# A change to a kernel

A Trainium2 kernel in raw Bass. Each change is traced through the code before it is run; then its result is given, and at the end why.

## The inputs

From the reference program:

~~~python
kernel_name = 'mk_gnn_resnorm_d4_gnn_r64_986ae4'
~~~

The reference program's inputs, by name, type and shape:

~~~text
x: float32 [100000, 64]
src: int32 [50000]
dst: int32 [50000]
edge_attr_8: float32 [50000, 8]
edge_type_8: int32 [50000]
edge_weight: float32 [50000]
L0_gnn_basis1: float32 [4, 64, 64]
L0_gnn_coeff1: float32 [8, 4]
L0_gnn_loop_w1: float32 [64, 64]
L0_gnn_bias1: float32 [64]
L0_gnn_basis2: float32 [4, 64, 64]
L0_gnn_coeff2: float32 [8, 4]
L0_gnn_loop_w2: float32 [64, 64]
L0_gnn_bias2: float32 [64]
L1_gnn_pp_W: float32 [64, 64]
L1_gnn_pp_b: float32 [64]
L1_gnn_pi_W1: float32 [128, 64]
L1_gnn_pi_b1: float32 [64]
L1_gnn_pi_W2: float32 [64, 512]
L1_gnn_ii_W: float32 [64, 64]
L1_gnn_ii_b: float32 [64]
L2_gnn_We0: float32 [64, 129]
L2_gnn_be0: float32 [64]
L2_gnn_Wn0: float32 [64, 128]
L2_gnn_bn0: float32 [64]
L2_gnn_We1: float32 [64, 129]
L2_gnn_be1: float32 [64]
L2_gnn_Wn1: float32 [64, 128]
L2_gnn_bn1: float32 [64]
L2_gnn_We2: float32 [64, 129]
L2_gnn_be2: float32 [64]
L2_gnn_Wn2: float32 [64, 128]
L2_gnn_bn2: float32 [64]
L3_gnn_W: float32 [8, 64, 64]
~~~

## The kernel

This version passes the check below. Parts that the changes do not touch are left out, as marked.

~~~python
from collections import namedtuple
from contextlib import ExitStack
import concourse.bass as bass
from concourse import mybir
F32 = mybir.dt.float32
BF16 = mybir.dt.bfloat16
I32 = mybir.dt.int32
ALU = mybir.AluOpType
ACT = mybir.ActivationFunctionType
AX = mybir.AxisListType
P = 128
D = 64
G = 4
W = G * P
K = 16
R = 8
NB = 4
SLOTS = 4
EPS = 1e-5
SLOPE = 0.01
SEED = 6
Group = namedtuple("Group", "n s i")
def build(nc, a, out):
    N = a["x"].shape[0]
    E = a["src"].shape[0]
    Q = -(-E // (2 * W)) * 2
    T = Q * G
# ... lines 28 to 30 left out
    CH = P * K
    FULL = N // CH
    TAILP = (N - FULL * CH) // K
    assert FULL * CH + TAILP * K == N
    CHUNKS = FULL + (TAILP > 0)
# ... lines 36 to 38 left out
    with ctx:
# ... lines 40 to 43 left out
        def dram(name, rows, cols=D):
            return nc.dram_tensor(name, [rows, cols], F32, kind="Internal").ap()
        base1 = dram("base1", N + W)
        base2 = dram("base2", N + W)
        base3 = dram("base3", N + W)
        mlp1 = dram("mlp1", N + W)
        mlp2 = dram("mlp2", N + W)
        mlp3 = dram("mlp3", N + W)
        base4 = dram("base4", N + W)
        p1 = dram("p1", N)
        x2 = dram("x2", N)
        x3 = dram("x3", N)
        rows_dst = dram("rows_dst", T, P)
        rows_src = dram("rows_src", T, P)
        ident = sb("ident", [P, P])
        epst = sb("epst", [P, 1])
        zero = sb("zero", [P, G, D])
        loop1 = sb("loop1", [P, P])
        loop2 = sb("loop2", [P, P])
        ppw = sb("ppw", [P, P])
        wna = [sb(f"wna{l}", [P, P]) for l in range(3)]
# ... lines 65 to 67 left out
        bas1 = sb("bas1", [P, NB, D])
        bas2 = sb("bas2", [P, NB, D])
# ... lines 70 to 75 left out
        bias = {n: sb("b_" + n, [P, D]) for n in names}
# ... lines 77 to 86 left out
        key = {"dst": sb("key_dst", [P, T]), "src": sb("key_src", [P, T])}
        ends = sb("ends", [P, Q, 2, G], I32)
        target = {"dst": sb("target_dst", [P, T], I32), "src": sb("target_src", [P, T], I32)}
        gap = {"dst": sb("gap_dst", [P, T]), "src": sb("gap_src", [P, T])}
# ... lines 91 to 93 left out
        coef1 = sb("coef1", [P, T, NB])
        coef2 = sb("coef2", [P, T, NB])
        coef3 = sb("coef3", [P, T, R])
        rows = [sb(f"rows{s}", [P, W]) for s in range(2)]
        rows2 = [sb(f"rows2{s}", [P, W]) for s in range(2)]
        ramp = sb("ramp", [P, W])
        gidx = [sb(f"gidx{s}", [P, 2, G], I32) for s in range(2)]
        sidx = [sb(f"sidx{s}", [P, G], I32) for s in range(2)]
        X = [sb(f"X{s}", [P, G, 2, D]) for s in range(2)]
        X1 = [x.rearrange("p k e d -> p (k e) d")[:, 0:G, :] for x in X]
        same = [sb(f"same{s}", [P, G, W]) for s in range(2)]
        cnt = [sb(f"cnt{s}", [P, 2, G]) for s in range(2)]
        same_b = [sb(f"same_b{s}", [P, G, W], BF16) for s in range(2)]
        XT = sb("XT", [P, W])
        hidT = sb("hidT", [D, W])
# ... lines 109 to 114 left out
        sums = [sb(f"sums{s}", [P, G, D]) for s in range(2)]
        big = [sb(f"big{s}", [P, 2 * K * D]) for s in range(2)]
# ... lines 117 to 121 left out
        terms = big[0].rearrange("p (k c) -> p k c", k=G)
# ... lines 123 to 126 left out
        sq = [big[s][:, K * D:2 * K * D] for s in range(2)]
        o1 = [sb(f"o1_{s}", [P, K, D]) for s in range(2)] + [
            x.rearrange("p k w -> p (k w)").bitcast(F32).rearrange("p (k d) -> p k d", d=D) for x in same_b]
# ... lines 130 to 163 stand in the diff
        ]
        def sem(name):
            return ctx.enter_context(nc.semaphore(name))
        class Count:
            def __init__(self, name, start):
                self.sem, self.at, self.total = sem(name), [], start
        counts = {}
        def counted(name, start=SEED):
            counts[name] = Count(name, start)
            return counts[name]
        loaded = [counted(f"loaded{s}", 0) for s in range(SLOTS)]
        stored = [counted(f"stored{s}", 0) for s in range(SLOTS)]
        rows2_in = [counted(f"rows2_in{s}", 0) for s in range(2)]
        rows_in = [counted(f"rows_in{s}", 0) for s in range(2)]
        gidx_in = [counted(f"gidx_in{s}", 0) for s in range(2)]
# ... lines 179 to 185 stand in the diff
                    "weighted", "reduced", "msg_biased", "msg_made", "high_made", "rest_made", "mid_made",
                    "parts_made", "msg_moved", "ranked", "flagged", "gap_taken", "target_made", "edge_term", "edge_biased", "hid_summed", "sumT_ready", "sumT_moved", "sum_ready", "sum_moved"]
        c = {n: counted(n) for n in per_item}
        pool_past = sem("pool_past")
# ... lines 190 to 192 left out
        for q in passes:
            for x in counts.values():
                x.at.append(x.total)
            if q["kind"] == "node":
# ... lines 197 to 200 left out
                used = {"none": [], "leaky": ["activated"],
# ... lines 202 to 205 left out
                used = used + (["transposed", "moved", "multiplied", "biased"] if does_mm(q) else [])
                used = used + (["completed"] if q["add"] else []) + (["doubled", "tanhed"] if q["tanh"] else [])
                for n in used:
                    c[n].total += CHUNKS
            else:
                ends_of = 1 if q["kind"] == "rel" else 2
# ... lines 212 to 218 left out
                used = ["compared", "x_used", "sum_ready", "sum_moved"] + (["activated"] if q["act"] else [])
# ... lines 220 to 222 left out
                if q["kind"] in ("pair", "mlp"):
                    used += ["hid_ready"]
                if q["kind"] == "pair":
                    used += ["hid_moved", "msg_biased", "msg_made"]
# ... lines 227 to 236 stand in the diff
        def item(name, i, n):
            return c[name].at[i] + n
# ... lines 239 to 241 left out
        cleared = sem("cleared")
# ... lines 243 to 281 left out
        def chunk_rows(t, at, parts):
            if isinstance(at, int):
                return t[at * CH:at * CH + parts * K, :].rearrange("(p k) d -> p k d", k=K)
            return t[bass.ds(at * CH, CH), :].rearrange("(p k) d -> p k d", k=K)
        def behind(g, lag, count=Q):
# ... lines 287 to 293 stand in the diff
                do(Group(n, n % 2, n // 2))
            with eng.Fori(0, loops) as i:
                for s in range(2):
                    do(Group(i * 2 + peel + s, s, i + peel // 2))
            for n in range(peel + 2 * loops, count + lag):
                do(Group(n, n % 2, n // 2))
        def pairs(eng, lag, do):
            steps(eng, lag, do, PAIRS, FULL // 2)
        def before(g, lag=0):
            g = behind(g, lag, PAIRS)
            if g is None:
                return []
            out = [(g.n * 2 + h, 2 * g.s + h, P, g.i) for h in range(2)]
# ... lines 307 to 312 stand in the diff
            for dst, src in setup_loads:
                sp.dma_start(dst, src).then_inc(setup_in, 16)
            n = 0
            for j, name in enumerate(("dst", "src")):
                sp.wait_ge(rows_made, j + 1)
                for k in range(TB):
                    m = min(P, T - k * P)
                    sp.dma_start((rows_dst, rows_src)[j][k * P:k * P + m, :], rowblk[0:m, k, :]).then_inc(rows_out, 16)
# ... lines 321 to 330 stand in the diff
                        for ch, s, parts, _ in before(g):
                            sp.wait_ge(c[last].sem, item(last, n, ch - SLOTS + 1))
                            sp.dma_start(in1[s][0:parts, :, :], chunk_rows(q["src"], ch, parts)
# ... lines 334 to 338 left out
                else:
                    table = rows_dst if q["by"] == "dst" else rows_src
                    tgt = target[q["by"]]
# ... lines 342 to 368 stand in the diff
            nc.gpsimd.memset(ident[:, :], 0.0).then_inc(made, 1)
            nc.gpsimd.memset(ramp[:, :], 1.0).then_inc(made, 1)
# ... lines 371 to 375 left out
            nc.gpsimd.affine_select(out=ramp, in_=ramp, compare_op=ALU.is_gt, fill=0.0, base=W - P,
                                    pattern=[[-1, W]], channel_multiplier=1).then_inc(made, 1)
            nc.gpsimd.iota(spare, pattern=[[0, Q], [P, G]], base=N, channel_multiplier=1).then_inc(made, 1)
            for t, x in spare_writes:
                pool.dma_start(t[N:N + W, :].rearrange("(p k) d -> p k d", k=G), zero[:, :, :]).then_inc(x.sem, 16)
            for n, q in enumerate(passes):
                if q["kind"] == "node":
# ... lines 383 to 386 left out
                    def store(g, q=q, n=n, ready=ready, buf=buf):
                        for ch, s, parts, _ in before(g):
                            for t, o in q["outs"]:
                                pool.wait_ge(c[ready[o]].sem, item(ready[o], n, ch + 1))
                                pool.sem_inc(pool_past, 1)
                                pool.dma_start(chunk_rows(t, ch, parts), buf[o][s][0:parts, :, :]
                                               ).then_inc(stored[s].sem, 16)
                    pairs(pool, 0, store)
# ... lines 395 to 412 stand in the diff
                        pool.wait_ge(sidx_in[g.s].sem, sidx_in[g.s].at[n] + 16 * (g.i + 1))
# ... lines 414 to 419 stand in the diff
                                in_=sums[g.s][:, k, :], in_offset=None, compute_op=ALU.add,
# ... lines 421 to 438 stand in the diff
        def bc_k(t, k):
            return t.unsqueeze(1).to_broadcast([P, k, D])
        @block.vector
        def _(dve):
            vec = nc.vector
            for name in by_dve:
                dve.sem_inc(c[name].sem, SEED)
# ... lines 446 to 455 left out
            dve.sem_inc(cleared, 1)
# ... lines 457 to 464 left out
            link(vec.tensor_scalar(pad, key["dst"], float(N), None, ALU.is_ge))
# ... lines 466 to 492 left out
            dve.sem_inc(turned, 1)
            dve.wait_ge(product, 4)
            link(vec.tensor_copy(fold.rearrange("p b d -> p (b d)"), mm[1][0:D, 0:R * D]))
            for j, name in enumerate(("dst", "src")):
# ... lines 497 to 502 left out
                dve.sem_inc(rows_made, 1)
            dve.sem_inc(setup_done, 1)
            for n, q in enumerate(passes):
                def after(name, cnt_, n=n):
                    dve.wait_ge(c[name].sem, item(name, n, cnt_))
                def sig(ins, name):
                    ins.then_inc(c[name].sem, 1)
                if q["kind"] == "node":
# ... lines 511 to 516 stand in the diff
                        group = before(g)
                        def arrived(s, i):
                            dve.wait_ge(loaded[s].sem, loaded[s].at[n] + 16 * n_in * (i + 1))
                        def free(s, i):
                            dve.wait_ge(stored[s].sem, stored[s].at[n] + 16 * len(q["outs"]) * i)
# ... lines 522 to 540 left out
                                sig(vec.tensor_reduce(stat[s][:, 0, :], in1[s][:, :, :], AX.X, ALU.add), "summed")
# ... lines 542 to 583 left out
                else:
# ... lines 585 to 589 left out
                    def compare(g, tok=tok, q=q, matrix=matrix):
                        dve.wait_ge(rows_in[g.s].sem, rows_in[g.s].at[n] + 16 * (g.i + 1))
                        after("sumT_ready" if q["kind"] == "mlp" else "sum_ready", g.n - 1)
                        for k in range(G):
                            last = vec.tensor_scalar(matrix[g.s][:, k, :], rows[g.s],
                                                     tok[:, bass.ds(g.n * G + k, 1)], None, ALU.is_equal)
                        sig(last, "compared")
                    def activate(g, q=q, ends_of=ends_of):
                        if q["act"]:
                            dve.wait_ge(gathered[g.s].sem, gathered[g.s].at[n] + 16 * G * ends_of * (g.i + 1))
                            x = X[g.s] if ends_of == 2 else X1[g.s]
                            sig(vec.scalar_tensor_tensor(out=x, in0=x, scalar=SLOPE, in1=x, op0=ALU.mult, op1=ALU.max),
                                "activated")
                    def rank(g, q=q):
                        name = q["rank"]
                        if name == "src":
                            dve.wait_ge(rows2_in[g.s].sem, rows2_in[g.s].at[n] + 16 * (g.i + 1))
                        row = rows[g.s] if name == "dst" else rows2[g.s]
                        for k in range(G):
                            m = (k + 1) * P
                            last = vec.scalar_tensor_tensor(
                                out=same[g.s][:, k, 0:m], in0=row[:, 0:m], scalar=key[name][:, bass.ds(g.n * G + k, 1)],
                                in1=ramp[:, W - m:W], op0=ALU.is_equal, op1=ALU.mult,
                                accum_out=cnt[g.s][:, 0, k:k + 1])
                        sig(last, "ranked")
                        at = bass.ds(g.n * G, G)
                        after("ranked", g.n + 1)
                        sig(vec.scalar_tensor_tensor(out=cnt[g.s][:, 0, :], in0=cnt[g.s][:, 0, :], scalar=0.5,
                                                     in1=pad[:, at], op0=ALU.is_gt, op1=ALU.max), "flagged")
                        after("flagged", g.n + 1)
                        sig(vec.tensor_tensor(cnt[g.s][:, 1, :], cnt[g.s][:, 0, :], gap[name][:, at], ALU.mult),
                            "gap_taken")
                        after("gap_taken", g.n + 1)
                        sig(vec.tensor_tensor(target[name][:, at], cnt[g.s][:, 1, :], key[name][:, at], ALU.add),
                            "target_made")
                    def weigh(g, q=q):
                        m = q["terms"]
                        after("reduced", g.n)
                        for h in range(2):
                            k = 2 * h
                            after("terms_ready", 2 * g.n + h + 1)
# ... lines 631 to 637 stand in the diff
                        if q["kind"] == "pair":
                            after("msg_biased", g.n)
                        sig(vec.tensor_reduce(raw, terms[:, :, 0:m * D].rearrange("p k (r d) -> p k d r", d=D),
                                              AX.X, ALU.add), "reduced")
                        if q["kind"] == "pair":
                            after("reduced", g.n + 1)
                            after("msg_made", g.n)
                            sig(vec.tensor_tensor(hid, raw, bc_k(bias["L1_gnn_ii_b"], G), ALU.add), "msg_biased")
# ... lines 646 to 650 left out
                    def part_low(g):
                        after("mid_made", g.n + 1)
                        sig(vec.tensor_tensor(parts[g.s][:, :, 2, :], rest, parts[g.s][:, :, 1, :], ALU.subtract),
                            "parts_made")
                    def join_sums(g):
                        after("sum_ready", g.n + 1)
# ... lines 657 to 677 stand in the diff
                        if behind(g, 3):
                            join_sums(behind(g, 3))
                        if behind(g, 1):
                            compare(behind(g, 1))
                        if behind(g, 2):
                            part_low(behind(g, 2))
# ... lines 684 to 689 stand in the diff
                                              ALU.mult), "edge_term")
                        after("edge_term", g.n + 1)
                        sig(vec.tensor_tensor(hid, hid, bc_k(bias[f"L2_gnn_be{q['layer']}"], G), ALU.add),
                            "edge_biased")
# ... lines 694 to 697 left out
                            "hid_summed")
                        after("hid_summed", g.n + 1)
# ... lines 700 to 712 stand in the diff
                    act.wait_ge(c[name].sem, item(name, n, cnt_))
                def sig(ins, name):
                    ins.then_inc(c[name].sem, 1)
                if q["kind"] == "node":
                    def chunks(g, q=q, n=n):
# ... lines 718 to 727 left out
                        if q["tanh"]:
# ... lines 729 to 731 left out
                            for ch, s, _, i in before(g):
                                after("normed", ch + 1)
                                act.wait_ge(stored[s].sem, stored[s].at[n] + 32 * i)
# ... lines 735 to 741 left out
                else:
# ... lines 743 to 764 left out
                    def part_mid(g):
                        after("rest_made", g.n + 1)
                        sig(sc.copy(parts[g.s][:, :, 1, :], rest), "mid_made")
                    def move_sums(g):
                        after("sum_ready", g.n + 1)
                        act.wait_ge(scattered[g.s].sem, scattered[g.s].at[n] + 16 * G * g.i)
                        sig(sc.copy(sums[g.s].rearrange("p k d -> p (k d)"), ps_sum), "sum_moved")
# ... lines 772 to 781 stand in the diff
                        if behind(g, 0):
                            move_pair(g)
# ... lines 784 to 787 left out
                    def mlp(g):
                        if behind(g, 0):
                            move_pair(g)
                        old = behind(g, 1)
                        if old:
                            after("sumT_ready", old.n + 1)
# ... lines 794 to 801 stand in the diff
            for name in by_pe:
                pe.sem_inc(c[name].sem, SEED)
# ... lines 804 to 806 left out
            for l in range(3):
                last = te.matmul(tp[0][:, (3 + l) * D:(4 + l) * D], wet_in[:, l, :], ident[0:D, 0:D],
                                 start=True, stop=True)
            last.then_inc(product, 1)
# ... lines 811 to 813 left out
            for l in range(3):
                last = te.transpose(tp[1][:, (3 + l) * D:(4 + l) * D],
                                    wnb_in[l][:, :, :].rearrange("p h d -> p (h d)"), ident[0:D, 0:D])
            last.then_inc(product, 1)
            for b in range(R):
                last = te.transpose(mm[0][0:D, b * D:(b + 1) * D], piw2b[:, b, :], ident[0:D, 0:D])
            last.then_inc(product, 1)
# ... lines 821 to 823 left out
            last.then_inc(product, 1)
# ... lines 825 to 830 left out
            for n, q in enumerate(passes):
                def after(name, cnt_, n=n):
                    pe.wait_ge(c[name].sem, item(name, n, cnt_))
                def sig(ins, name):
                    ins.then_inc(c[name].sem, 1)
# ... lines 836 to 863 left out
                else:
                    ends_of = 1 if q["kind"] == "rel" else 2
                    def turn_pair(g, q=q, ends_of=ends_of):
                        if q["act"]:
                            after("activated", g.n + 1)
                        else:
                            pe.wait_ge(gathered[g.s].sem, gathered[g.s].at[n] + 16 * G * ends_of * (g.i + 1))
                        after("pair_moved", g.n)
                        x = X[g.s].rearrange("p k e d -> p (k e d)")
                        for k in range(G * ends_of // 2):
                            last = te.transpose(ps_pair[:, k * P:(k + 1) * P], x[:, k * P:(k + 1) * P], ident)
                        sig(last, "pair_transposed")
                        after("pair_transposed", g.n + 1)
                        pe.sem_inc(c["x_used"].sem, 1)
                    def hidden(g, q=q):
                        after("pair_moved", g.n + 1)
                        after("hid_summed", g.n)
                        for k in range(G):
                            last = te.matmul(ps_hid[:, k * D:(k + 1) * D], XT[:, k * P:(k + 1) * P], we[q["layer"]],
                                             start=True, stop=True)
                        sig(last, "hid_ready")
                    def hidden_turned(g):
                        after("pair_moved", g.n + 1)
                        after("hid_moved", g.n)
                        sig(te.matmul(ps_hidT, piw1, XT, start=True, stop=True), "hid_ready")
                    def make_terms(g, q=q):
                        after("pair_moved" if q["kind"] == "rel" else "hid_moved", g.n + 1)
                        mat = q["mat"].rearrange("p r d -> p (r d)")
                        for k in range(G):
                            if q["kind"] == "rel":
                                h = k % 2 * D
                                x, w = XT[h:h + D, k // 2 * P:(k // 2 + 1) * P], mat[h:h + D, :]
                            else:
# ... lines 897 to 903 stand in the diff
                        after("parts_made", g.n + 1)
                        after("compared", g.n + 1)
                        after("sum_moved", g.n)
                        for t in range(G):
                            for k in range(G):
                                last = te.matmul(ps_parts[:, t, :], same_b[g.s][:, k, t * P:(t + 1) * P],
# ... lines 910 to 912 left out
                    def add_up_turned(g):
# ... lines 914 to 916 left out
                        for k in range(G):
                            last = te.matmul(ps_sumT, msg[:, k, :], same[g.s][:, k, :],
                                             start=(k == 0), stop=(k == G - 1))
                        sig(last, "sumT_ready")
                    def project(g, q=q):
                        after("sumT_moved", g.n + 1)
                        after("sum_moved", g.n)
                        for k in range(G):
                            last = te.matmul(ps_sum[:, k * D:(k + 1) * D], sumT[:, k * P:(k + 1) * P],
# ... lines 926 to 933 left out
                    def pair(g):
# ... lines 935 to 942 left out
                    def mlp(g):
# ... lines 944 to 946 left out
                            add_up_turned(behind(g, 1))
                        if behind(g, 0):
# ... lines 949 to 956 stand in the diff
        "L1_gnn_pp_W", "L1_gnn_pp_b", "L1_gnn_pi_W1", "L1_gnn_pi_b1", "L1_gnn_pi_W2", "L1_gnn_ii_W", "L1_gnn_ii_b",
# ... lines 958 to 973 left out
~~~

## The check

Each version is built for the chip and then run in the instruction-level simulator with its race detector on. The run must end, and the outputs must be finite and agree with the reference within bounds. A version can fail by a data race, a semaphore race, a deadlock, NaN or inf, wrong values, a read of memory that it has not written, or a refusal by the build. The simulator fills memory that was never written with NaN and refuses most reads of bytes that still belong to an earlier tile. The race detector takes semaphore waits and drains, with what follows from them, as order. Queue order serves between TensorE's matmuls and transposes, except in the row-tile case below; on another engine it does not order a compute instruction's write after an earlier compute instruction's read, whatever the distance. It also counts as data races, when nothing orders them, two engines on one PSUM bank and 32-partition quadrant, reads included; two matmuls from different row tiles of one tiling mode into one bank and quadrant; and two Pool instructions in which different Q7 cores both read or both write the same 16 partitions, the cores being counted from each operand's start partition. A wait on an engine's compute instruction covers its earlier compute instructions. Most reads of SBUF or PSUM bytes last written under another tensor's name are refused, padding included.

## Change 1, to the kernel above

~~~diff
--- before.py
+++ after.py
@@ -130,34 +130,45 @@
         o2 = [same[s // 2][:, 2 * (s % 2):2 * (s % 2) + 2, :].rearrange("p a (b d) -> p (a b) d", d=D)
               for s in range(SLOTS)]
         stat = [sb(f"stat{s}", [P, 5, K]) for s in range(SLOTS)]
+        assert CHUNKS == Q // 2 and FULL == CHUNKS - 1
+        HK = K // 2
+        dense_x = [in1[s][:, 0:HK, :] for s in range(2)]
+        dense_xT = [big[1][:, s * W:(s + 1) * W] for s in range(2)]
+        dense_out = o1[0]
+        nothing = in2[0]
         spread = ps("spread", [P, 4 * W])
         tp = [spread[:, 2 * W * s:2 * W * (s + 1)] for s in range(2)]
         mm = [ps(f"mm{s}", [P, 2 * W]) for s in range(2)]
         ps_hid = mm[0][:, 0:G * D]
         ps_hidT = mm[0][0:D, 0:W]
         ps_pair = mm[0][:, W:2 * W]
-        ps_terms = spread.rearrange("p (k c) -> p k c", k=G)
+        ps_terms = {m: spread[:, 0:G * m * D].rearrange("p (k c) -> p k c", k=G) for m in (NB, R)}
         ps_parts = mm[1].rearrange("p (k c) -> p k c", k=G)[:, :, 0:3 * D]
         ps_sumT = tp[1][0:D, 0:W]
         ps_sum = mm[1][:, W:W + G * D]
+        ps_dense_T = {"rel": mm[0][:, 0:W], "mlp": mm[1][:, 0:W]}
+        ps_dense = {"rel": spread[:, 2 * W:3 * W], "mlp": spread[:, 0:W]}
         def node(src, prep, outs, mat=None, shift=None, src2=None, add=False, tanh=False):
             return dict(kind="node", src=src, src2=src2, prep=prep, mat=mat, shift=shift, add=add, tanh=tanh, outs=outs)
         def edge(kind, table, to, by="dst", **more):
-            more.setdefault("rank", None)
-            return dict(kind=kind, table=table, to=to, by=by, behind={"mlp": 2, "rel": 4, "pair": 4}[kind], **more)
+            for name in ("rank", "dense", "fill"):
+                more.setdefault(name, None)
+            return dict(kind=kind, table=table, to=to, by=by, rows={"mlp": 0, "rel": 1, "pair": 0}[kind],
+                        behind={"mlp": 2, "rel": 4, "pair": 4}[kind], **more)
+        def dense(src, mat, shift, leaky):
+            return dict(src=src, mat=mat, shift=shift, leaky=leaky)
         passes = [
-            node(a["x"], "none", [(base1, "o1")], loop1, "L0_gnn_bias1"),
-            edge("rel", a["x"], base1, coef=coef1, mat=bas1, terms=NB, act=False, rank="dst"),
-            node(base1, "leaky", [(base2, "o1")], loop2, "L0_gnn_bias2", src2=a["x"], add=True),
-            edge("rel", base1, base2, coef=coef2, mat=bas2, terms=NB, act=True, rank="src"),
+            edge("rel", a["x"], base1, coef=coef1, mat=bas1, terms=NB, act=False, rank="dst",
+                 dense=dense(a["x"], loop1, "L0_gnn_bias1", False), fill=(base2, a["x"])),
+            edge("rel", base1, base2, coef=coef2, mat=bas2, terms=NB, act=True, rank="src",
+                 dense=dense(base1, loop2, "L0_gnn_bias2", True)),
             node(base2, "norm", [(base3, "o1"), (p1, "o2")], ppw, "L1_gnn_pp_b", tanh=True),
             edge("pair", p1, base3, by="src", coef=attr, mat=fold, terms=R, act=False),
             node(base3, "norm", [(mlp1, "o1"), (x2, "o2")], wna[0], "L2_gnn_bn0"),
-            edge("mlp", x2, mlp1, layer=0, act=False),
-            node(mlp1, "leaky", [(mlp2, "o1")], wna[1], "L2_gnn_bn1"),
-            edge("mlp", mlp1, mlp2, layer=1, act=True),
-            node(mlp2, "leaky", [(mlp3, "o1")], wna[2], "L2_gnn_bn2"),
-            edge("mlp", mlp2, mlp3, layer=2, act=True),
+            edge("mlp", x2, mlp1, layer=0, act=False, fill=(mlp2, None)),
+            edge("mlp", mlp1, mlp2, layer=1, act=True,
+                 dense=dense(mlp1, wna[1], "L2_gnn_bn1", True), fill=(mlp3, None)),
+            edge("mlp", mlp2, mlp3, layer=2, act=True, dense=dense(mlp2, wna[2], "L2_gnn_bn2", True)),
             node(mlp3, "leaky add norm", [(x3, "o1"), (base4, "o1")], src2=x2),
             edge("rel", x3, base4, coef=coef3, mat=w3, terms=R, act=False),
             node(base4, "norm", [(out, "o1")]),
@@ -179,7 +190,10 @@
         sidx_in = [counted(f"sidx_in{s}", 0) for s in range(2)]
         gathered = [counted(f"gathered{s}", 0) for s in range(2)]
         scattered = [counted(f"scattered{s}", 0) for s in range(2)]
-        per_item = ["activated", "added", "summed", "averaged", "centered", "squared", "sq_summed",
+        dense_in = [counted(f"dense_in{s}", 0) for s in range(2)]
+        dense_added = counted("dense_added", 0)
+        filled = counted("filled", 32)
+        per_item = ["dense_turned", "dense_moved", "dense_made", "dense_done", "dense_activated", "activated", "added", "summed", "averaged", "centered", "squared", "sq_summed",
                     "rooted", "inverted", "normed", "doubled", "transposed", "moved", "multiplied", "biased",
                     "completed", "tanhed",
                     "compared", "x_used", "pair_transposed", "pair_moved", "hid_ready", "hid_moved", "terms_ready",
@@ -227,10 +241,17 @@
                 if q["kind"] == "mlp":
                     used += ["edge_term", "edge_biased", "hid_summed", "msg_moved", "sumT_ready", "sumT_moved"]
                 used += ["ranked", "flagged", "gap_taken", "target_made"] if q["rank"] else []
+                if q["dense"]:
+                    used += ["dense_turned", "dense_moved", "dense_made", "dense_done"]
+                    used += ["dense_activated"] if q["dense"]["leaky"] else []
+                    dense_added.total += 16 * CHUNKS
+                    for s in range(2):
+                        dense_in[s].total += 16 * CHUNKS
+                filled.total += 16 * CHUNKS * (q["fill"] is not None)
                 for n in used:
                     c[n].total += Q * (2 if n in ("terms_ready", "weighted") else 1)
         spare_writes = list(zip([base1, base2, base3, mlp1, mlp2, mlp3, base4],
-                                [stored[0], stored[1], stored[2], stored[3], scattered[0], scattered[1], scattered[1]]))
+                                [stored[0], stored[1], stored[2], stored[3], scattered[0], scattered[1], dense_added]))
         for _, x in spare_writes:
             x.total += 16
             x.at = [n + 16 for n in x.at]
@@ -287,7 +308,7 @@
             s = (g.s - lag) % 2
             at = Group(g.n - lag, s, g.i + (g.s - lag - s) // 2)
             return None if isinstance(at.n, int) and not 0 <= at.n < count else at
-        def steps(eng, lag, do, count=Q, alike=Q):
+        def steps(eng, lag, do, count=Q, alike=2 * FULL):
             peel = lag + lag % 2
             loops = (alike - peel) // 2
             for n in range(peel):
@@ -307,6 +328,8 @@
             if isinstance(g.n, int):
                 out = [(ch, s, P if ch < FULL else TAILP, i) for ch, s, _, i in out if ch < CHUNKS]
             return out
+        def part_of(h):
+            return TAILP if isinstance(h.i, int) and h.i == FULL else P
         @block.sync
         def _(sp):
             sp.wait_ge(cleared, 1)
@@ -321,10 +344,11 @@
                     n += 16
                 sp.wait_ge(rows_out, n)
             for n, q in enumerate(passes):
+                if n:
+                    for s in range(2):
+                        sp.wait_ge(scattered[s].sem, scattered[s].at[n])
+                    sp.wait_ge(dense_added.sem, dense_added.at[n])
                 if q["kind"] == "node":
-                    if n:
-                        for s in range(2):
-                            sp.wait_ge(scattered[s].sem, scattered[s].at[n])
                     last = {"none": "transposed", "leaky": "activated"}.get(q["prep"], "normed")
                     last = "completed" if q["add"] else last
                     def load(g, q=q, n=n, last=last):
@@ -342,27 +366,34 @@
                     if q["by"] == "src":
                         sp.wait_ge(c["target_made"].sem, c["target_made"].at[n])
                     def load(g, q=q, n=n, table=table, tgt=tgt):
-                        now = behind(g, 0)
+                        now, at, old = behind(g, 0), behind(g, q["rows"]), behind(g, q["behind"])
                         if now:
                             sp.wait_ge(c["x_used"].sem, item("x_used", n, now.n - 1))
                             sp.dma_start(gidx[now.s], ends[:, bass.ds(now.n, 1), :, :].rearrange("p a e t -> p (a e) t")
                                          ).then_inc(gidx_in[now.s].sem, 16)
-                            sp.wait_ge(c["compared"].sem, item("compared", n, now.n - 1))
-                            if q["rank"]:
-                                sp.wait_ge(c["ranked"].sem, item("ranked", n, now.n - 1))
-                            sp.dma_start(rows[now.s], table[bass.ds(now.n * G, G), :]
-                                         .rearrange("t p -> (t p)").partition_broadcast(P)).then_inc(rows_in[now.s].sem, 16)
-                            if q["rank"] == "src":
-                                sp.dma_start(rows2[now.s], rows_src[bass.ds(now.n * G, G), :]
-                                             .rearrange("t p -> (t p)").partition_broadcast(P)
-                                             ).then_inc(rows2_in[now.s].sem, 16)
-                        old = behind(g, q["behind"])
                         if old:
                             if q["rank"] == "dst":
                                 sp.wait_ge(c["target_made"].sem, item("target_made", n, old.n + 1))
                                 sp.sem_inc(sp_past, 1)
                             sp.wait_ge(scattered[old.s].sem, scattered[old.s].at[n] + 16 * G * old.i)
                             sp.dma_start(sidx[old.s], tgt[:, bass.ds(old.n * G, G)]).then_inc(sidx_in[old.s].sem, 16)
+                        if at:
+                            sp.wait_ge(c["compared"].sem, item("compared", n, at.n - 1))
+                            if q["rank"]:
+                                sp.wait_ge(c["ranked"].sem, item("ranked", n, at.n - 1))
+                            sp.dma_start(rows[at.s], table[bass.ds(at.n * G, G), :]
+                                         .rearrange("t p -> (t p)").partition_broadcast(P)).then_inc(rows_in[at.s].sem, 16)
+                            if q["rank"] == "src":
+                                sp.dma_start(rows2[at.s], rows_src[bass.ds(at.n * G, G), :]
+                                             .rearrange("t p -> (t p)").partition_broadcast(P)
+                                             ).then_inc(rows2_in[at.s].sem, 16)
+                        half = behind(g, 1)
+                        if q["dense"] and half:
+                            sp.wait_ge(c["dense_turned"].sem, item("dense_turned", n, half.n - 1))
+                            m = part_of(half)
+                            sp.dma_start(dense_x[half.s][0:m, :, :],
+                                         chunk_rows(q["dense"]["src"], half.i, m)[:, half.s * HK:(half.s + 1) * HK, :]
+                                         ).then_inc(dense_in[half.s].sem, 16)
                     steps(sp, q["behind"], load)
         @block.gpsimd
         def _(pool):
@@ -395,18 +426,35 @@
                 else:
                     for s in range(SLOTS):
                         pool.wait_ge(stored[s].sem, stored[s].at[n])
+                    if n:
+                        for s in range(2):
+                            pool.wait_ge(scattered[s].sem, scattered[s].at[n])
+                        pool.wait_ge(dense_added.sem, dense_added.at[n])
+                    if q["dense"]:
+                        pool.wait_ge(filled.sem, filled.at[n])
                     ends_of = 1 if q["kind"] == "rel" else 2
-                    def gather(g, q=q, n=n, ends_of=ends_of):
-                        pool.wait_ge(c["x_used"].sem, item("x_used", n, g.n - 1))
+                    def gather(g, part, q=q, n=n, ends_of=ends_of):
+                        if part == 0:
+                            pool.wait_ge(c["x_used"].sem, item("x_used", n, g.n - 1))
+                            pool.sem_inc(pool_past, 1)
+                            pool.wait_ge(gidx_in[g.s].sem, gidx_in[g.s].at[n] + 16 * (g.i + 1))
+                            pool.sem_inc(pool_past, 1)
+                        for j in range(G * ends_of // 2):
+                            k, e = divmod(part * G * ends_of // 2 + j, ends_of)
+                            pool.indirect_dma_start(
+                                out=X[g.s][:, k, e, :] if ends_of == 2 else X1[g.s][:, k, :], out_offset=None,
+                                in_=q["table"][0:N, :],
+                                in_offset=bass.IndirectOffsetOnAxis(ap=gidx[g.s][:, e, k:k + 1], axis=0),
+                            ).then_inc(gathered[g.s].sem, 16)
+                    def add_dense(g, q=q, n=n):
+                        pool.wait_ge(c["dense_done"].sem, item("dense_done", n, 2 * g.i + 2))
                         pool.sem_inc(pool_past, 1)
-                        pool.wait_ge(gidx_in[g.s].sem, gidx_in[g.s].at[n] + 16 * (g.i + 1))
+                        last = behind(g, q["behind"] - 3) or Group(Q - 1, 1, Q // 2 - 1)
+                        pool.wait_ge(scattered[last.s].sem, scattered[last.s].at[n] + 16 * G * (last.i + 1))
                         pool.sem_inc(pool_past, 1)
-                        for e in range(ends_of):
-                            for k in range(G):
-                                pool.indirect_dma_start(
-                                    out=X[g.s][:, k, e, :] if ends_of == 2 else X1[g.s][:, k, :], out_offset=None, in_=q["table"][0:N, :],
-                                    in_offset=bass.IndirectOffsetOnAxis(ap=gidx[g.s][:, e, k:k + 1], axis=0),
-                                ).then_inc(gathered[g.s].sem, 16)
+                        m = part_of(g)
+                        pool.dma_start(chunk_rows(q["to"], g.i, m), dense_out[0:m, :, :], accum_op=ALU.add
+                                       ).then_inc(dense_added.sem, 16)
                     def scatter(g, q=q, n=n):
                         pool.wait_ge(c["sum_moved"].sem, item("sum_moved", n, g.n + 1))
                         pool.sem_inc(pool_past, 1)
@@ -414,6 +462,10 @@
                         pool.sem_inc(pool_past, 1)
                         pool.wait_ge(scattered[1 - g.s].sem, scattered[1 - g.s].at[n] + 16 * G * (g.i + g.s))
                         pool.sem_inc(pool_past, 1)
+                        if q["dense"]:
+                            chunks = g.i + g.s - (4 - q["behind"]) // 2
+                            pool.wait_ge(dense_added.sem, dense_added.at[n] + 16 * chunks)
+                            pool.sem_inc(pool_past, 1)
                         for k in range(G):
                             pool.indirect_dma_start(
                                 out=q["to"], out_offset=bass.IndirectOffsetOnAxis(ap=sidx[g.s][:, k:k + 1], axis=0),
@@ -421,18 +473,22 @@
                             ).then_inc(scattered[g.s].sem, 16)
                     def fetch_and_add(g, q=q):
                         if behind(g, 0):
-                            gather(g)
+                            gather(g, 0)
+                        if q["dense"] and g.s and behind(g, 4):
+                            add_dense(behind(g, 4))
+                        if behind(g, 0):
+                            gather(g, 1)
                         if behind(g, q["behind"]):
                             scatter(behind(g, q["behind"]))
-                    steps(pool, q["behind"], fetch_and_add)
+                    steps(pool, 4 if q["dense"] else q["behind"], fetch_and_add)
             for s in range(SLOTS):
                 pool.wait_ge(stored[s].sem, stored[s].total)
-        by_dve = ["activated", "added", "summed", "averaged", "centered", "sq_summed", "inverted", "normed",
+        by_dve = ["dense_done", "dense_activated", "activated", "added", "summed", "averaged", "centered", "sq_summed", "inverted", "normed",
                   "biased", "completed", "compared", "weighted", "reduced", "msg_biased", "rest_made", "parts_made",
                   "msg_moved", "edge_term", "edge_biased", "hid_summed", "ranked", "flagged", "gap_taken", "target_made"]
-        by_act = ["squared", "rooted", "doubled", "moved", "tanhed", "pair_moved", "hid_moved", "msg_made",
+        by_act = ["dense_moved", "squared", "rooted", "doubled", "moved", "tanhed", "pair_moved", "hid_moved", "msg_made",
                   "high_made", "mid_made", "sumT_moved", "sum_moved"]
-        by_pe = ["transposed", "multiplied", "pair_transposed", "hid_ready", "terms_ready", "sumT_ready",
+        by_pe = ["dense_turned", "dense_made", "transposed", "multiplied", "pair_transposed", "hid_ready", "terms_ready", "sumT_ready",
                  "sum_ready", "x_used"]
         def bc_d(t):
             return t.unsqueeze(2).to_broadcast([P, t.shape[1], D])
@@ -511,6 +567,7 @@
                     if n:
                         for s in range(2):
                             dve.wait_ge(scattered[s].sem, scattered[s].at[n])
+                        dve.wait_ge(dense_added.sem, dense_added.at[n])
                     prep = q["prep"]
                     n_in = 1 + (q["src2"] is not None)
                     def chunks(g, q=q, n=n, prep=prep, n_in=n_in):
@@ -631,7 +688,7 @@
                             cf = q["coef"][:, bass.ds(g.n * G + k, 2), :].unsqueeze(3).to_broadcast([P, 2, m, D])
                             sig(vec.tensor_tensor(
                                 terms[:, k:k + 2, 0:m * D].rearrange("p k (r d) -> p k r d", d=D),
-                                ps_terms[:, k:k + 2, 0:m * D].rearrange("p k (r d) -> p k r d", d=D), cf, ALU.mult),
+                                ps_terms[m][:, k:k + 2, :].rearrange("p k (r d) -> p k r d", d=D), cf, ALU.mult),
                                 "weighted")
                         after("weighted", 2 * g.n + 2)
                         after("rest_made", g.n)
@@ -657,21 +714,38 @@
                         dve.wait_ge(scattered[g.s].sem, scattered[g.s].at[n] + 16 * G * g.i)
                         sig(vec.tensor_reduce(sums[g.s], ps_parts.rearrange("p k (c d) -> p k d c", d=D), AX.X,
                                               ALU.add), "sum_moved")
+                    def dense_leaky(h):
+                        dve.wait_ge(dense_in[h.s].sem, dense_in[h.s].at[n] + 16 * (h.i + 1))
+                        x = dense_x[h.s]
+                        sig(vec.scalar_tensor_tensor(out=x, in0=x, scalar=SLOPE, in1=x, op0=ALU.mult, op1=ALU.max),
+                            "dense_activated")
+                    def dense_finish(h, q=q):
+                        after("dense_made", h.n + 1)
+                        dve.wait_ge(dense_added.sem, dense_added.at[n] + 16 * h.i)
+                        sig(vec.tensor_tensor(dense_out[:, h.s * HK:(h.s + 1) * HK, :],
+                                              ps_dense[kind].rearrange("p (k d) -> p k d", d=D),
+                                              bc_k(bias[q["dense"]["shift"]], HK), ALU.add), "dense_done")
+                    def both(g, q=q):
+                        do[kind](g)
+                        if q["dense"]:
+                            if q["dense"]["leaky"] and behind(g, 1):
+                                dense_leaky(behind(g, 1))
+                            if behind(g, 3):
+                                dense_finish(behind(g, 3))
                     def rel(g, q=q):
                         if behind(g, 2):
                             part_rest(behind(g, 2))
+                        if behind(g, 0):
+                            activate(g)
+                        if behind(g, 2):
+                            compare(behind(g, 2))
+                            part_low(behind(g, 2))
+                            if q["rank"]:
+                                rank(behind(g, 2))
+                        if behind(g, 1):
+                            weigh(behind(g, 1))
                         if behind(g, 3):
                             join_sums(behind(g, 3))
-                        if behind(g, 0):
-                            activate(g)
-                        if behind(g, 1):
-                            compare(behind(g, 1))
-                        if behind(g, 2):
-                            part_low(behind(g, 2))
-                        if behind(g, 1):
-                            if q["rank"]:
-                                rank(behind(g, 1))
-                            weigh(behind(g, 1))
                     def pair(g):
                         if behind(g, 2):
                             part_rest(behind(g, 2))
@@ -684,6 +758,8 @@
                         if behind(g, 1):
                             weigh(behind(g, 1))
                     def mlp(g, q=q):
+                        if not behind(g, 0):
+                            return
                         compare(g)
                         after("msg_moved", g.n)
                         sig(vec.tensor_tensor(hid, bc_k(wet[q["layer"]], G), bc_d(weight[:, bass.ds(g.n * G, G)]),
@@ -700,13 +776,18 @@
                         after("sumT_ready", g.n)
                         sig(vec.scalar_tensor_tensor(out=msg, in0=hid, scalar=SLOPE, in1=hid, op0=ALU.mult,
                                                      op1=ALU.max), "msg_moved")
-                    kind = q["kind"]
-                    steps(dve, {"rel": 3, "pair": 3, "mlp": 0}[kind], {"rel": rel, "pair": pair, "mlp": mlp}[kind])
+                    kind, do = q["kind"], {"rel": rel, "pair": pair, "mlp": mlp}
+                    steps(dve, 3 if q["dense"] or kind != "mlp" else 0, both)
         @block.scalar
         def _(act):
             sc = nc.scalar
             for name in by_act:
                 act.sem_inc(c[name].sem, SEED)
+            act.wait_ge(cleared, 1)
+            act.dma_start(base1[0:FULL * CH, :].rearrange("(c p k) d -> p c (k d)", p=P, k=K),
+                          nothing.rearrange("p k d -> p (k d)").unsqueeze(1).to_broadcast([P, FULL, K * D])
+                          ).then_inc(filled.sem, 16)
+            act.dma_start(chunk_rows(base1, FULL, TAILP), nothing[0:TAILP, :, :]).then_inc(filled.sem, 16)
             act.wait_ge(setup_done, 1)
             for n, q in enumerate(passes):
                 def after(name, cnt_, n=n):
@@ -772,10 +853,9 @@
                     def rel(g):
                         if behind(g, 2):
                             part_high(behind(g, 2))
+                            part_mid(behind(g, 2))
                         if behind(g, 0):
                             move_pair(g)
-                        if behind(g, 2):
-                            part_mid(behind(g, 2))
                     def pair(g):
                         if behind(g, 2):
                             part_high(behind(g, 2))
@@ -794,8 +874,21 @@
                             after("sum_ready", old.n)
                             sig(sc.copy(sumT, ps_sumT), "sumT_moved")
                             move_sums(old)
-                    kind = q["kind"]
-                    steps(act, 1 if kind == "mlp" else 2, {"rel": rel, "pair": pair, "mlp": mlp}[kind])
+                    def dense_move(h):
+                        after("dense_turned", h.n + 1)
+                        after("dense_made", h.n - 1)
+                        sig(sc.copy(dense_xT[h.s], ps_dense_T[kind]), "dense_moved")
+                    def both(g, q=q):
+                        do[kind](g)
+                        if q["dense"] and behind(g, 2):
+                            dense_move(behind(g, 2))
+                        if q["fill"] and g.s == 0 and behind(g, 0):
+                            to, rows_of = q["fill"]
+                            m = part_of(g)
+                            act.dma_start(chunk_rows(to, g.i, m), nothing[0:m, :, :] if rows_of is None else
+                                          chunk_rows(rows_of, g.i, m)).then_inc(filled.sem, 16)
+                    kind, do = q["kind"], {"rel": rel, "pair": pair, "mlp": mlp}
+                    steps(act, 1 if kind == "mlp" and not q["dense"] else 2, both)
         @block.tensor
         def _(pe):
             te = nc.tensor
@@ -897,7 +990,7 @@
                                 x, w = hidT[:, k * P:(k + 1) * P], mat
                             if k % 2 == 0:
                                 after("weighted", 2 * g.n - 1 + k // 2)
-                            last = te.matmul(ps_terms[:, k, 0:q["terms"] * D], x, w, start=True, stop=True)
+                            last = te.matmul(ps_terms[q["terms"]][:, k, :], x, w, start=True, stop=True)
                             if k % 2:
                                 sig(last, "terms_ready")
                     def add_up(g):
@@ -949,8 +1042,33 @@
                             hidden(g)
                         if behind(g, 1):
                             project(behind(g, 1))
-                    kind = q["kind"]
-                    steps(pe, {"rel": 3, "pair": 3, "mlp": 1}[kind], {"rel": rel, "pair": pair, "mlp": mlp}[kind])
+                    def dense_multiply(h, q=q):
+                        after("dense_moved", h.n + 1)
+                        after("dense_done", h.n)
+                        for k in range(HK // 2):
+                            last = te.matmul(ps_dense[kind][:, k * P:(k + 1) * P],
+                                             dense_xT[h.s][:, k * P:(k + 1) * P], q["dense"]["mat"],
+                                             start=True, stop=True)
+                        sig(last, "dense_made")
+                    def dense_turn(h, q=q):
+                        if q["dense"]["leaky"]:
+                            after("dense_activated", h.n + 1)
+                        else:
+                            pe.wait_ge(dense_in[h.s].sem, dense_in[h.s].at[n] + 16 * (h.i + 1))
+                        after("dense_moved", h.n)
+                        for k in range(HK // 2):
+                            last = te.transpose(ps_dense_T[kind][:, k * P:(k + 1) * P],
+                                                dense_x[h.s][:, 2 * k:2 * k + 2, :].rearrange("p k d -> p (k d)"), ident)
+                        sig(last, "dense_turned")
+                    def both(g, q=q):
+                        if q["dense"]:
+                            if behind(g, 3):
+                                dense_multiply(behind(g, 3))
+                            if behind(g, 2):
+                                dense_turn(behind(g, 2))
+                        do[kind](g)
+                    kind, do = q["kind"], {"rel": rel, "pair": pair, "mlp": mlp}
+                    steps(pe, 3 if q["dense"] or kind != "mlp" else 1, both)
 _INS = ["x", "src", "dst", "edge_attr_8", "edge_type_8", "edge_weight",
         "L0_gnn_basis1", "L0_gnn_coeff1", "L0_gnn_loop_w1", "L0_gnn_bias1",
         "L0_gnn_basis2", "L0_gnn_coeff2", "L0_gnn_loop_w2", "L0_gnn_bias2",
~~~

### Trace

1. The diff, hunk by hunk.
- @@130: new views `dense_x` (in `in1[0..1]`), `dense_xT` (in `big[1]`), `dense_out = o1[0]`, `nothing = in2[0]`. `ps_terms` is repacked per `m`; `ps_dense_T` and `ps_dense` are new PSUM views. Four node passes are folded into edge passes.
- @@179, @@227: semaphores `dense_in[0..1]`, `dense_added`, `filled` (start 32) and five per-item counters; the `base4` spare write is counted on `dense_added`.
- @@287, @@307: `alike=2*FULL`; `part_of`.
- @@321, @@342: SP gets pass-head waits, a `rows` load lagged by `q["rows"]`, and the `dense_x` load.
- @@395 to @@421: Pool gets pass-head waits, a split gather, `add_dense`, and a scatter wait on `dense_added`.
- @@511 to @@700: DVE gets `dense_leaky`, `dense_finish` and a reordered `rel`.
- @@700 to @@794: ACT gets fill DMAs and `dense_move`; `part_mid` moves up.
- @@897, @@949: PE gets `dense_multiply` and `dense_turn`.

2. PSUM banks. W = 512 fp32 is one bank. `spread` has banks S0 to S3, `mm[0]` has A0 and A1, `mm[1]` has B0 and B1.
- Dense rel passes have `terms=NB`, so `ps_terms[4]` spans 4·4·64 = 1024 columns, S0 and S1. `ps_dense["rel"]` is S2, `ps_dense_T["rel"]` is A0, `ps_pair` is A1, `ps_parts` is B0 and B1. These are disjoint.
- Dense mlp passes use `ps_hid` A0, `ps_pair` A1, `ps_sumT` S2, `ps_sum` B1, `ps_dense_T` B0, `ps_dense` S0. No two names share a bank.
- `ps_terms[8]` spans 2048 columns, as before.

3. Packed `ps_terms[4]`. Slices k=0,1 now share S0, and k=2,3 share S1. Before, each k had a bank: `spread.rearrange("p (k c) -> p k c", k=G)` gives c = 512. Against DVE the order holds: `weigh` reads `[:, k:k+2]`, one bank, after `terms_ready` 2n+h+1, and PE waits `after("weighted", 2*g.n - 1 + k//2)` before rewriting it. Between the two matmuls the picture differs. For rel, `h = k % 2 * D` and `x, w = XT[h:h+D, ...], mat[h:h+D, :]`. So k=0 contracts over partitions 0 to 63 and k=1 over 64 to 127. The Trainium skill, "TensorE: Matmul & The Clock Gate", takes the row position of a tile from the operands' start partition, so these are row tiles 0 and 64 of one 64-row mode. Each output has M = 128, all four quadrants. k=0 writes S0 columns 0 to 255, and k=1 writes S0 columns 256 to 511. Is anything placed between them? The only wait stands under `if k % 2 == 0:` and the only signal under `if k % 2:`. k=0 signals nothing and k=1 waits for nothing. The Trainium skill, "PSUM — Partial Sum Buffer", states that different row tiles may not reach one bank at once and that software has to order them; disjoint columns do not help. The check counts this pair as a data race. It occurs at group 0 of pass 0 (`terms=NB`), and again for k=2,3 in S1.

4. Can an earlier fault come first? The assertion `CHUNKS == Q // 2` depends on N and E, 100000 and 50000 in the input list: Q = 98 and CHUNKS = 49, so it holds. `nothing = in2[0]` is read after `act.wait_ge(cleared, 1)`; the lines before `dve.sem_inc(cleared, 1)` are left out, so the writer of `in2[0]` cannot be checked. No new SBUF tensor is allocated. Eight semaphores with `counted` for DMAs and items are added in total (2+1+1+5 = 9, corrected), well below 256. The `accum_op` DMA is issued from Pool, the queue that allows it.

5. `filled`. It starts at 32 for the two `base1` DMAs, so `filled.at[0] = 32` and Pool waits for both. Each fill pass adds 16·CHUNKS, and ACT issues a fill for even n in 0 to Q-2, which is Q/2 = CHUNKS DMAs. Every wait is at a pass total. ACT issues the first `base2` fill after `move_pair(0)`, which follows Pool's gather, which follows the wait for 32. That wait is therefore met by the two setup DMAs alone.

6. `dense_in` counts. Each slot receives Q/2 = CHUNKS loads, matching `16 * CHUNKS`. The load for half h waits `dense_turned` h-1, which covers the transposes of half h-2 on that slot. On the last chunk only TAILP partitions are loaded, but all 128 are transposed; the rest hold earlier chunks under the same name `in1[s]`, and `add_dense` stores only `[0:m]`.

7. `add_dense` against the scatters, rel (`behind` 4). At step g=5 it handles half 1, chunk 0. `last = behind(h, 1)` is group 0 and the wait is `scattered[0] + 64`; scatter(0) was issued at step 4. Scatter(1), later in step 5, has chunks = 0+1-0 = 1 and waits for that add. Scatter(2) has chunks = 1. For the last half, Q-1, `last` = Q-2, issued at step Q+2, one step before. These alternate cleanly.

8. The same for mlp (`behind` 2). `behind(h, -1)` is group h+1: at step 5 this is scatter(2), issued at step 4. Scatter(3) has chunks = 1+1-1 = 1. Scatter(0) has chunks = -1, which is 16 below `at[n]`; the spare write makes `at[n]` at least 16, so the value stays non-negative and is already passed. For h = Q-1 the fallback `Group(Q-1, 1, Q//2-1)` waits for the last scatter. No cycle arises.

9. Dense pipeline buffers. `dense_xT[h.s]` is rewritten after `dense_made` h-1, the matmuls of half h-2. `ps_dense_T` is rewritten after `dense_moved` h. `ps_dense` is rewritten after `dense_done` h. `dense_out` is rewritten after `dense_added + 16*h.i`. Each reuse has its wait. `dense_xT` lies in `big[1]` and `terms` in `big[0]`.

10. Reordered DVE `rel`. `compare(n)` runs at step n+2 and its rows are loaded at SP step n+1 after `compared` n-1. `join_sums(g-3)` needs `add_up` of PE step g, which needs `parts_made` and `compared` from DVE step g-1. `dense_finish(g-3)` needs `dense_multiply` at the head of PE step g, fed by ACT step g-1. PE's `rel` body and `part_high` are left out, so the full cycle cannot be closed from the printed lines; the printed waits all point backwards.

11. Forecast. Step 3 gives a fault that is present on every schedule: two matmuls from row tiles 0 and 64 into bank S0 with no semaphore between them, in the first group of pass 0. The open item of step 4, the contents of `nothing`, rests on unseen lines and is only possible. The run is expected to stop with a data race on the `ps_terms[4]` bank.

Verdict before the run: it fails with a data race (chance of passing: 6 in 100).

### Result

The version failed with a data race.

~~~text
PsumBankConflict: PSUM bank conflict (core 0): PE WRITE(spread) and the earlier PE WRITE(spread) both use PSUM bank 0, partitions 0-31, and nothing orders them: the earlier instruction is PE instruction #39 and engine PE is only synchronized with PE instructions through #38. PSUM collision: two Tensor Engine matmuls from different row tiles (stationary operands at SBUF partitions 0 and 64, tiling mode 64x128) write the same PSUM bank quadrant (partitions 0-127 and 0-127) without ordering. The PE array runs different row tiles of one tiling mode concurrently; on trn2 this is NRT error 1004 (PSUM_COLLISION) at 4 or more fp32 columns per matmul and silently wrong sums at 1-2 columns.
Prior Instruction I-8790 :  PE Matmult wait:S[weighted]>=5 out=[dt.float32@spread_set:[[2048, 128], [1, 256]]] in=[dt.float32@bas1_set:[[256, 64], [1, 256]], dt.float32@XT_set:[[512, 64], [1, 128]]] start_tensor_calc=True stop_tensor_calc=True tile_size=(64, 128) tile_position=(0, 0) 
Current Instruction I-8791 :  PE Matmult out=[dt.float32@spread_set+256:[[2048, 128], [1, 256]]] in=[dt.float32@bas1_set+16384:[[256, 64], [1, 256]], dt.float32@XT_set+32768:[[512, 64], [1, 128]]] start_tensor_calc=True stop_tensor_calc=True tile_size=(64, 128) tile_position=(64, 0)  update:S[terms_ready]++1
~~~

## Trying a fix

Step 3 found it: PE instruction #39 (row tile 0, k=0) and I-8791 (row tile 64, `spread_set+256`, k=1) share bank 0 unordered. This repair orders each pair in S0 and S1; a separate count leaves every `terms_ready` wait, printed or left out, as it is.

~~~diff
--- before.py
+++ after.py
@@ -197,5 +197,5 @@
                     "rooted", "inverted", "normed", "doubled", "transposed", "moved", "multiplied", "biased",
                     "completed", "tanhed",
-                    "compared", "x_used", "pair_transposed", "pair_moved", "hid_ready", "hid_moved", "terms_ready",
+                    "compared", "x_used", "pair_transposed", "pair_moved", "hid_ready", "hid_moved", "tile_made", "terms_ready",
                     "weighted", "reduced", "msg_biased", "msg_made", "high_made", "rest_made", "mid_made",
                     "parts_made", "msg_moved", "ranked", "flagged", "gap_taken", "target_made", "edge_term", "edge_biased", "hid_summed", "sumT_ready", "sumT_moved", "sum_ready", "sum_moved"]
@@ -242,4 +242,5 @@
                     used += ["edge_term", "edge_biased", "hid_summed", "msg_moved", "sumT_ready", "sumT_moved"]
                 used += ["ranked", "flagged", "gap_taken", "target_made"] if q["rank"] else []
+                used += ["tile_made"] if q.get("terms") == NB else []
                 if q["dense"]:
                     used += ["dense_turned", "dense_moved", "dense_made", "dense_done"]
@@ -250,5 +251,5 @@
                 filled.total += 16 * CHUNKS * (q["fill"] is not None)
                 for n in used:
-                    c[n].total += Q * (2 if n in ("terms_ready", "weighted") else 1)
+                    c[n].total += Q * (2 if n in ("tile_made", "terms_ready", "weighted") else 1)
         spare_writes = list(zip([base1, base2, base3, mlp1, mlp2, mlp3, base4],
                                 [stored[0], stored[1], stored[2], stored[3], scattered[0], scattered[1], dense_added]))
@@ -490,5 +491,5 @@
                   "high_made", "mid_made", "sumT_moved", "sum_moved"]
         by_pe = ["dense_turned", "dense_made", "transposed", "multiplied", "pair_transposed", "hid_ready", "terms_ready", "sumT_ready",
-                 "sum_ready", "x_used"]
+                 "sum_ready", "x_used", "tile_made"]
         def bc_d(t):
             return t.unsqueeze(2).to_broadcast([P, t.shape[1], D])
@@ -991,7 +992,11 @@
                             if k % 2 == 0:
                                 after("weighted", 2 * g.n - 1 + k // 2)
+                            elif q["terms"] == NB:
+                                after("tile_made", 2 * g.n + k // 2 + 1)
                             last = te.matmul(ps_terms[q["terms"]][:, k, :], x, w, start=True, stop=True)
                             if k % 2:
                                 sig(last, "terms_ready")
+                            elif q["terms"] == NB:
+                                sig(last, "tile_made")
                     def add_up(g):
                         after("parts_made", g.n + 1)
~~~

Each even matmul of a packed group now signals its completion, and the odd one waits for it before writing the same bank. The count rises by two per group, matching 2·Q per pass, and the wait is on an earlier instruction of the same engine, so it adds no cycle. The next even matmul is already ordered by `weighted`. The remaining risk is a second fault in left-out lines or in the new dense work, which the first stop hid. Chance of passing: 77 in 100.

The patched version passed the check.

The run confirms that the five-part patch clears the race in the simulator; it was not run on a chip. It cures the fault: each odd matmul of a packed pair now waits for the even one's completion. It gives up the overlap of the two row tiles. Giving each row tile its own bank, with `make_terms` and `weigh` reordered, would cure it too. The count, seed and wait were tested together.

## Why change 1 failed

The rule comes from the message and from the Trainium skill, "PSUM — Partial Sum Buffer": different row tiles of one tiling mode must not write one bank and quadrant unordered, even at disjoint columns. The same loop stood in the earlier kernel, where each k had a 512-column bank of its own. Both sources give status 1004 on trn2 at four or more fp32 columns per matmul, and these write 256; no chip run is shown.

The trace in hindsight. Step 3 decided it. Its second pair, k=2,3 in S1, was not reached by the failing run; the patch orders it too. Step 4's "Eight semaphores" is false; the count is 2+1+1+5 = 9, as the step itself then says. Steps 4 and 10 rested on left-out lines. The failing run already shows that the assertion holds, since the build went through. The patched version, which keeps the packing, the fills and the dense pipeline, closes the doubts on `nothing` and on a wait cycle for the simulator only.

To carry over. When PSUM slices are packed more tightly, recompute the bank of each matmul output and compare the start partitions of the operands. Matmuls from different row tiles of one tiling mode that now share a bank and quadrant must not write it unordered, even at disjoint columns; separate banks or an order between them, such as a semaphore wait, cure this.
